# A change to a kernel

A Trainium2 kernel in raw Bass. Each change is traced through the code before it is run; then its result is given, and at the end why.

## The inputs

From the reference program:

~~~python
kernel_name = 'mk_rec_standalone_d1_rec_c916c6'
_drawn_inputs = setup_inputs
def setup_inputs(seed: int = 0):
    np.random.seed(seed)
    _w = jnp.asarray
    def _rec_inputs():
        import jax
        import jax.numpy as jnp
        _rk = jax.random.key(seed)
        r_embedded_features = -0.000611745 + 1.00059 * jax.random.normal(jax.random.fold_in(_rk, 1), (1024, 39, 16), jnp.float32)
        return r_embedded_features
    r_embedded_features = _rec_inputs()
    def _L0_rec_setup():
        import jax, jax.numpy as jnp
        import numpy as np
        B, F0, D = (4096, 39, 16)
        CIN = [128, 128, 128]
        def _cin_layer(X0, Xi, W, b):
            H = W.shape[0]
            F0_, Fi = (X0.shape[1], Xi.shape[1])
            Wr = W.reshape(H, F0_, Fi)
            return jnp.einsum('hjk,bjd,bkd->bhd', Wr, X0, Xi) + b[None, :, None]
        key = jax.random.key(seed)
        ks = jax.random.split(key, 4)
        x = jax.random.normal(ks[0], (B, F0, D), dtype=jnp.float32)
        fields = [F0] + CIN
        inp = {'embedded_features': x}
        for i in range(len(CIN)):
            cin = F0 * fields[i]
            cout = fields[i + 1]
            kw = jax.random.fold_in(ks[1], i)
            inp[f'W{i}'] = jax.random.normal(kw, (cout, cin), dtype=jnp.float32) / np.sqrt(cin)
            inp[f'b{i}'] = jnp.zeros((cout,), dtype=jnp.float32)
        return inp
    _L0_rec_all = _L0_rec_setup()
    _L0_rec_in = {k: v for k, v in _L0_rec_all.items() if k in ('W0', 'b0', 'W1', 'b1', 'W2', 'b2', )}
    del _L0_rec_all
    return {
        "r_embedded_features": r_embedded_features,
        "L0_rec_W0": _L0_rec_in["W0"],
        "L0_rec_b0": _L0_rec_in["b0"],
        "L0_rec_W1": _L0_rec_in["W1"],
        "L0_rec_b1": _L0_rec_in["b1"],
        "L0_rec_W2": _L0_rec_in["W2"],
        "L0_rec_b2": _L0_rec_in["b2"],
    }
def setup_inputs(seed=0):
    import zlib
    import numpy as np
    out = dict(_drawn_inputs(seed))
    spreads = {'L0_rec_b0': (0.0, 0.1), 'L0_rec_b1': (0.0, 0.1), 'L0_rec_b2': (0.0, 0.1)}
    factors = {}
    for name, (base, spread) in spreads.items():
        noise = np.random.default_rng([zlib.crc32(name.encode()), seed]).standard_normal(out[name].shape)
        drawn = base * np.exp(spread * noise) if base else spread * noise
        out[name] = jnp.asarray(drawn.astype(out[name].dtype))
    for name, factor in factors.items():
        out[name] = (out[name] * factor).astype(out[name].dtype)
    return out
~~~

## The kernel

This version passes the check below.

~~~python
from contextlib import ExitStack
import concourse.bass as bass
import numpy as np
from concourse import mybir
P = 128
BATCH, FIELDS, EMB = 1024, 39, 16
HID = 128
COLS = BATCH * EMB
TILE_B = P // EMB
STEP = 512
TILES = STEP // P
NSTEPS = COLS // STEP
PER_TRIP = 4
TRIPS = NSTEPS // PER_TRIP
TRIP_TILES = PER_TRIP * TILES
TRIP_B = TRIP_TILES * TILE_B
COPIES = P // FIELDS
ROWS = COPIES * FIELDS
SHIFTS = (FIELDS + 1) // 2
GROUPS = -(-SHIFTS // COPIES)
CJ = 4
CHUNKS = -(-FIELDS // CJ)
JX = FIELDS + 1
ACT_CHUNKS = tuple(range(0, CHUNKS, 2))
DVE_CHUNKS = tuple(range(1, CHUNKS, 2))
NA = len(ACT_CHUNKS)
ND = sum(min(CJ, FIELDS - CJ * c) for c in DVE_CHUNKS)
BANKS = 4
FORM_AT = [4 * g for g in range(GROUPS)]
ROUND_AT = [r + 1 for r in FORM_AT]
LOW_AT = [r + 2 for r in FORM_AT]
SUM_AT = [r + 6 for r in FORM_AT]
X1_AT = SUM_AT[-1] + 2
SPLIT_AT, PAIR_AT, SAVE_AT = 6, 2, 4
R_FROM, R_CHUNKS = CHUNKS + 6, 6
F32 = mybir.dt.float32
F32R = mybir.dt.float32r
ALU = mybir.AluOpType
ACT = mybir.ActivationFunctionType
AX_X = mybir.AxisListType.X
def fields_of(c):
    return slice(CJ * c, min(CJ * c + CJ, FIELDS))
def own_chunk(chunks, at):
    return min(t * CHUNKS + c for t in range(TILES) for c in chunks if t * CHUNKS + c >= at)
def act_through(tile, c):
    return NA * (tile + 1) + ACT_CHUNKS.index(c) + 1
def dve_through(tile, c):
    return ND * (tile + 1) + sum(fields_of(k).stop - fields_of(k).start for k in DVE_CHUNKS if k <= c)
def cin_kernel(nc, x_twice, x_rep, x_row, w0a, w0b, w1, w2, b0, b1, b2, out):
    with ExitStack() as ctx:
        def sb(name, shape, dt=F32):
            return ctx.enter_context(nc.sbuf_tensor(name, shape, dt))
        def psum(name, shape):
            return ctx.enter_context(nc.psum_tensor(name, shape, F32))
        def sem(name):
            return ctx.enter_context(nc.semaphore(name))
        y = [psum(f"y{b}", [P, CJ, HID]) for b in range(BANKS)]
        z = psum("z", [ROWS, STEP])
        x1_ps = psum("x1_ps", [P, STEP])
        pair_ps = psum("pair_ps", [P, TILE_B, JX])
        r_ps = psum("r_ps", [P, TRIP_B])
        w0_a = sb("w0_a", [ROWS, GROUPS, HID])
        w0_b = sb("w0_b", [ROWS, GROUPS, HID])
        w0_h = sb("w0_h", [ROWS, GROUPS, HID], F32R)
        w0_l = sb("w0_l", [ROWS, GROUPS, HID], F32R)
        w1_h = sb("w1_h", [P, FIELDS, HID], F32R)
        w1_l = sb("w1_l", [P, FIELDS, HID], F32R)
        w2_s = sb("w2_s", [P, FIELDS, HID])
        b0_s = sb("b0_s", [P, 1])
        b0_16 = sb("b0_16", [P, 1])
        b1_row = sb("b1_row", [P, HID])
        b2_s = sb("b2_s", [P, 1])
        b2_16 = sb("b2_16", [P, 1])
        xs = [sb(f"xs{p}", [ROWS, GROUPS, STEP]) for p in range(2)]
        xr = [sb(f"xr{p}", [ROWS, STEP]) for p in range(2)]
        xn = [sb(f"xn{p}", [P, TILES, JX]) for p in range(2)]
        xn_h = [sb(f"xn_h{p}", [P, TILES, JX], F32R) for p in range(2)]
        xn_l = [sb(f"xn_l{p}", [P, TILES, JX], F32R) for p in range(2)]
        diag_h = [sb(f"diag_h{p}", [P, TILES, TILE_B, JX], F32R) for p in range(2)]
        diag_l = [sb(f"diag_l{p}", [P, TILES, TILE_B, JX], F32R) for p in range(2)]
        x1_h = [sb(f"x1_h{p}", [P, STEP], F32R) for p in range(2)]
        x1_l = [sb(f"x1_l{p}", [P, STEP], F32R) for p in range(2)]
        z_h = [sb(f"z_h{p}", [ROWS, STEP], F32R) for p in range(2)]
        z_l = [sb(f"z_l{p}", [ROWS, STEP], F32R) for p in range(2)]
        acc_d = [sb(f"acc_d{p}", [P, 2, HID]) for p in range(2)]
        acc_a = [sb(f"acc_a{p}", [P, CJ, HID]) for p in range(2)]
        prod = [sb(f"prod{p}", [P, CJ, HID]) for p in range(NA - 1)]
        x2 = [sb(f"x2_{p}", [P, HID]) for p in range(2)]
        x2_h = [sb(f"x2_h{p}", [P, HID], F32R) for p in range(2)]
        x2_l = [sb(f"x2_l{p}", [P, HID], F32R) for p in range(2)]
        pair = sb("pair", [P, JX, TRIP_B])
        w1_f = pair[:, 0:FIELDS, :]
        out0 = sb("out0", [P, BATCH + STEP // EMB])
        out1 = sb("out1", [P, TRIP_B + BATCH])
        out2 = sb("out2", [P, TRIP_B + BATCH])
        s_w0_in = sem("s_w0_in")
        s_consts = sem("s_consts")
        s_w1 = [sem(f"s_w1_{q}") for q in range(CHUNKS)]
        s_w2 = sem("s_w2")
        s_x = [sem(f"s_x{p}") for p in range(2)]
        s_xn = [sem(f"s_xn{p}") for p in range(2)]
        s_diag = [sem(f"s_diag{p}") for p in range(2)]
        s_clear = sem("s_clear")
        s_w0 = sem("s_w0")
        s_w0h = sem("s_w0h")
        s_w0l = sem("s_w0l")
        s_w1h = sem("s_w1h")
        s_w1l = sem("s_w1l")
        s_ones = sem("s_ones")
        s_z = sem("s_z")
        s_zh = sem("s_zh")
        s_zl = sem("s_zl")
        s_sum0 = sem("s_sum0")
        s_x1h = sem("s_x1h")
        s_x1l = sem("s_x1l")
        s_out0 = sem("s_out0")
        s_y = [sem(f"s_y{b}") for b in range(BANKS)]
        s_dve = sem("s_dve")
        s_act = sem("s_act")
        s_chain = sem("s_chain")
        s_x2 = sem("s_x2")
        s_x2h = sem("s_x2h")
        s_x2l = sem("s_x2l")
        s_xnh = sem("s_xnh")
        s_xnl = sem("s_xnl")
        s_pair = sem("s_pair")
        s_pair_sb = sem("s_pair_sb")
        s_r = sem("s_r")
        s_out1 = sem("s_out1")
        s_out2 = sem("s_out2")
        s_last = sem("s_last")
        s_store = sem("s_store")
        block = ctx.enter_context(nc.Block())
        z_first = [z[:, :], y[0][0:ROWS, :, :].rearrange("p j h -> p (j h)")]
        LOW_AFTER = 2
        CHAIN = NA + 1
        XCOLS = x_twice.shape[1]
        X_LOADS, DIAG_LOADS = 16 * (COPIES + 1), 16 * 2 * TILE_B
        def filled(i, q):
            return PER_TRIP * TILES * CHUNKS // BANKS * i + q // BANKS + 1
        @block.sync
        def _(sp):
            def load_x(g, par):
                cols = bass.ds(g * STEP, STEP)
                for c in range(COPIES):
                    rows = x_twice[c:c + FIELDS, cols]
                    src = bass.AP(tensor=rows.tensor, offset=rows.offset,
                                  ap=[[XCOLS, FIELDS], [COPIES * XCOLS, GROUPS], [1, STEP]])
                    sp.dma_start(xs[par][c * FIELDS:(c + 1) * FIELDS, :, :], src).then_inc(s_x[par], 16)
                sp.dma_start(xr[par][:, :], x_rep[:, cols]).then_inc(s_x[par], 16)
            def load_xn(g, par):
                sp.dma_start(xn[par][:, :, :], x_row[bass.ds(g * P, P), :, :]).then_inc(s_xn[par], 16)
            def place_diag(g, par):
                sp.wait_ge(s_xnl, g + 1)
                for diag, parts in ((diag_h, xn_h), (diag_l, xn_l)):
                    for b in range(TILE_B):
                        rows = slice(b * EMB, (b + 1) * EMB)
                        sp.dma_start(diag[par][rows, :, b, :].bitcast(F32),
                                     parts[par][rows, :, :].bitcast(F32)).then_inc(s_diag[par], 16)
            for dst, src in ((w0_a, w0a), (w0_b, w0b)):
                sp.dma_start(dst[:, :, :].rearrange("p g m -> p (g m)"), src).then_inc(s_w0_in, 16)
            load_x(0, 0)
            sp.dma_start(b0_s[:, :], b0.rearrange("(h o) -> h o", o=1)).then_inc(s_consts, 16)
            sp.dma_start(b2_s[:, :], b2.rearrange("(h o) -> h o", o=1)).then_inc(s_consts, 16)
            sp.dma_start(b1_row[:, :], b1.rearrange("(o h) -> o h", o=1).to_broadcast([P, HID])).then_inc(s_consts, 16)
            load_xn(0, 0)
            w1_v = w1.rearrange("k (j h) -> k j h", h=HID)
            for q in range(CHUNKS):
                sp.dma_start(w1_f[:, fields_of(q), :], w1_v[:, fields_of(q), :]).then_inc(s_w1[q], 16)
            sp.dma_start(w2_s[:, :, :].rearrange("p j h -> p (j h)"), w2).then_inc(s_w2, 16)
            sp.wait_ge(s_clear, 4)
            place_diag(0, 0)
            with sp.Fori(0, TRIPS) as i:
                for a in range(PER_TRIP):
                    g, par = PER_TRIP * i + a + 1, (a + 1) % 2
                    sp.wait_ge(s_out0, g)
                    load_x(g, par)
                    sp.wait_ge(s_dve, TILES * ND * (g - 1) + ND)
                    sp.wait_ge(s_act, TILES * NA * (g - 1) + NA)
                    load_xn(g, par)
                    place_diag(g, par)
            sp.wait_ge(s_last, 1)
            sp.dma_start(out[0], out0[:, 0:BATCH]).then_inc(s_store, 16)
            sp.wait_ge(s_out1, TRIPS + 1)
            sp.dma_start(out[1], out1[:, TRIP_B:]).then_inc(s_store, 16)
            sp.wait_ge(s_out2, TRIPS + 2)
            sp.dma_start(out[2], out2[:, TRIP_B:]).then_inc(s_store, 16)
            sp.wait_ge(s_store, 48)
        @block.tensor
        def _(pe):
            def split_matmul(out_, w_h, w_l, m_h, m_l, start, stop):
                pe.matmul(out_, w_h, m_h, start=start, stop=False)
                pe.matmul(out_, w_h, m_l, start=False, stop=False)
                return pe.matmul(out_, w_l, m_h, start=False, stop=stop)
            def sum_products(g, odd, t):
                par = (odd + t) % 2
                pe.wait_ge(s_zl, GROUPS * g + t + 1)
                if t == 0:
                    pe.wait_ge(s_out0, g + 1)
                split_matmul(x1_ps[:, :], w0_h[:, t, :], w0_l[:, t, :], z_h[par][:, :], z_l[par][:, :],
                             t == 0, t == GROUPS - 1).then_inc(s_sum0, 1)
            def layer1(i, a, t, c):
                q = (a * TILES + t) * CHUNKS + c
                bank = q % BANKS
                tile, before = TRIP_TILES * i + (q - BANKS) // CHUNKS, (q - BANKS) % CHUNKS
                if before in ACT_CHUNKS:
                    pe.wait_ge(s_act, act_through(tile, before))
                else:
                    pe.wait_ge(s_dve, dve_through(tile, before))
                js, cols = fields_of(c), slice(t * P, t * P + P)
                split_matmul(y[bank][:, 0:js.stop - js.start, :], x1_h[a % 2][:, cols], x1_l[a % 2][:, cols],
                             w1_h[:, js, :], w1_l[:, js, :], True, True).then_inc(s_y[bank], 1)
            def pair_sums(tile, u):
                pe.wait_ge(s_x2l, tile + 3)
                pe.wait_ge(s_pair_sb, tile + 3)
                par, t = u // TILES % 2, u % TILES
                split_matmul(pair_ps[:, :, :], x2_h[u % 2][:, :], x2_l[u % 2][:, :],
                             diag_h[par][:, t, :, :], diag_l[par][:, t, :, :], True, True).then_inc(s_pair, 1)
            def layer2(i, js):
                if js.start == 0:
                    pe.wait_ge(s_pair_sb, TRIP_TILES * i + 3)
                    pe.wait_ge(s_out2, i + 1)
                for j in range(js.start, js.stop):
                    last = pe.matmul(r_ps[:, :], w2_s[:, j, :], pair[:, j, :],
                                     start=(j == 0), stop=(j == FIELDS - 1))
                if js.stop == FIELDS:
                    last.then_inc(s_r, 1)
            pe.wait_ge(s_w0h, 1)
            pe.wait_ge(s_w0l, 1)
            for t in range(GROUPS):
                sum_products(0, 0, t)
            pe.wait_ge(s_clear, 5)
            pe.wait_ge(s_w1h, CHUNKS)
            pe.wait_ge(s_w1l, CHUNKS)
            pe.wait_ge(s_w2, 16)
            with pe.Fori(0, TRIPS) as i:
                for a in range(PER_TRIP):
                    g = PER_TRIP * i + a + 1
                    pe.wait_ge(s_x1l, g)
                    for t in range(TILES):
                        u = a * TILES + t
                        for c in range(CHUNKS):
                            r = t * CHUNKS + c
                            if r in SUM_AT:
                                sum_products(g, a + 1, SUM_AT.index(r))
                            if c == PAIR_AT:
                                if t == 2:
                                    pe.wait_ge(s_diag[a % 2], DIAG_LOADS * (PER_TRIP // 2 * i + a // 2 + 1))
                                pair_sums(TRIP_TILES * i + u - 2, (u - 2) % TRIP_TILES)
                            n = u * CHUNKS + c - R_FROM
                            if 0 <= n < R_CHUNKS:
                                layer2(i, slice(n * FIELDS // R_CHUNKS, (n + 1) * FIELDS // R_CHUNKS))
                            layer1(i, a, t, c)
            pair_sums(TRIPS * TRIP_TILES - 2, TRIP_TILES - 2)
            pair_sums(TRIPS * TRIP_TILES - 1, TRIP_TILES - 1)
            layer2(TRIPS, slice(0, FIELDS))
        @block.scalar
        def _(act):
            def round_z(g, odd, t, z=z[:, :]):
                par = (odd + t) % 2
                act.wait_ge(s_z, GROUPS * g + t + 1)
                if not isinstance(g, int) or t > 1:
                    act.wait_ge(s_sum0, GROUPS * g + t - 1)
                act.activation(z_h[par][:, :], z, ACT.Copy).then_inc(s_zh, 1)
            def round_x1(g, par):
                act.wait_ge(s_sum0, GROUPS * g + GROUPS)
                act.activation(x1_h[par][:, :], x1_ps[:, :], ACT.Identity, bias=b0_s[:, 0:1]).then_inc(s_x1h, 1)
            def weigh(i, a, t, c):
                q = (a * TILES + t) * CHUNKS + c
                bank = q % BANKS
                tile = TRIP_TILES * i + a * TILES + t
                k = ACT_CHUNKS.index(c)
                if k == 0:
                    act.wait_ge(s_x2, tile + 1)
                    dst = acc_a[t % 2]
                else:
                    act.wait_ge(s_chain, CHAIN * tile + k)
                    dst = prod[k - 1]
                act.wait_ge(s_y[bank], filled(i, q))
                for s in range(CJ):
                    last = act.activation(dst[:, s, :], y[bank][:, s, :], ACT.Copy,
                                          scale=xn[a % 2][:, t, CJ * c + s:CJ * c + s + 1])
                last.then_inc(s_act, 1)
            def round_x2(tile, par):
                act.wait_ge(s_x2, tile + 3)
                act.activation(x2_h[par][:, :], x2[par][:, :], ACT.Copy).then_inc(s_x2h, 1)
            def round_xn(g, par, loads):
                act.wait_ge(s_xn[par], loads)
                act.activation(xn_h[par][:, :, :], xn[par][:, :, :], ACT.Copy).then_inc(s_xnh, 1)
            def save_pair(tile, u):
                act.wait_ge(s_pair, tile + 3)
                act.activation(pair[:, :, TILE_B * u:TILE_B * u + TILE_B],
                               pair_ps[:, :, :].rearrange("k b j -> k j b"), ACT.Copy).then_inc(s_pair_sb, 1)
            act.wait_ge(s_w0, 1)
            act.activation(w0_h[:, :, :], w0_a[:, :, :], ACT.Copy).then_inc(s_w0h, 1)
            act.activation(prod[-1][0:ROWS, 0, 0:2], w0_a[:, 0, 0:2], ACT.Copy).then_inc(s_act, NA)
            act.activation(prod[-1][0:ROWS, 1, 0:2], w0_a[:, 0, 0:2], ACT.Copy).then_inc(s_pair_sb, 1)
            act.wait_ge(s_consts, 3 * 16)
            for q in range(CHUNKS):
                if q < GROUPS:
                    round_z(0, 0, q, z_first[q % 2])
                if q == GROUPS:
                    round_x1(0, 0)
                act.wait_ge(s_w1[q], 16)
                act.activation(w1_h[:, fields_of(q), :], w1_f[:, fields_of(q), :], ACT.Copy).then_inc(s_w1h, 1)
            round_xn(0, 0, 16)
            act.wait_ge(s_w1l, CHUNKS)
            act.wait_ge(s_ones, 1)
            with act.Fori(0, TRIPS) as i:
                for a in range(PER_TRIP):
                    g = PER_TRIP * i + a + 1
                    act.wait_ge(s_xn[a % 2], 16 * (PER_TRIP // 2 * i + a // 2) + 16)
                    for t in range(TILES):
                        u = a * TILES + t
                        for c in ACT_CHUNKS:
                            r = t * CHUNKS + c
                            for k in range(GROUPS):
                                if r == own_chunk(ACT_CHUNKS, ROUND_AT[k]):
                                    round_z(g, a + 1, k)
                            if r == own_chunk(ACT_CHUNKS, X1_AT):
                                round_x1(g, (a + 1) % 2)
                            if c == SPLIT_AT:
                                round_x2(TRIP_TILES * i + u - 1, (u - 1) % 2)
                            if (t, c) == (2, 0):
                                round_xn(g, (a + 1) % 2, 16 * (PER_TRIP // 2 * i + (a + 1) // 2 + 1))
                            if c == SAVE_AT:
                                if u == 2:
                                    act.wait_ge(s_out1, i + 1)
                                save_pair(TRIP_TILES * i + u - 2, (u - 2) % TRIP_TILES)
                            weigh(i, a, t, c)
            round_x2(TRIPS * TRIP_TILES - 1, 1)
            save_pair(TRIPS * TRIP_TILES - 2, TRIP_TILES - 2)
            save_pair(TRIPS * TRIP_TILES - 1, TRIP_TILES - 1)
        @block.vector
        def _(dve):
            def form_z(g, par, t, z=z[:, :]):
                dve.tensor_tensor(z, xs[par][:, t, :], xr[par][:, :], ALU.mult).then_inc(s_z, 1)
            def low_z(g, odd, t, z=z[:, :]):
                par = (odd + t) % 2
                dve.wait_ge(s_zh, GROUPS * g + t + 1)
                dve.tensor_tensor(z_l[par][:, :], z, z_h[par][:, :].bitcast(F32),
                                  ALU.subtract).then_inc(s_zl, 1)
            def low_x1(g, par):
                dve.wait_ge(s_x1h, g + 1)
                dve.scalar_tensor_tensor(out=x1_l[par][:, :], in0=x1_ps[:, :], scalar=b0_s[:, 0:1],
                                         in1=x1_h[par][:, :].bitcast(F32), op0=ALU.add,
                                         op1=ALU.subtract).then_inc(s_x1l, 1)
                dve.tensor_reduce(out0[:, bass.ds(g * (STEP // EMB), STEP // EMB)],
                                  x1_ps[:, :].rearrange("h (b d) -> h b d", d=EMB), AX_X,
                                  ALU.add).then_inc(s_out0, 1)
            def low_xn(par):
                dve.tensor_tensor(xn_l[par][:, :, :], xn[par][:, :, :], xn_h[par][:, :, :].bitcast(F32),
                                  ALU.subtract).then_inc(s_xnl, 1)
            def weigh(i, a, t, c):
                q = (a * TILES + t) * CHUNKS + c
                bank = q % BANKS
                tile = TRIP_TILES * i + a * TILES + t
                done = dve_through(tile - 1, DVE_CHUNKS[-1])
                for s in range(fields_of(c).stop - fields_of(c).start):
                    x = xn[a % 2][:, t, CJ * c + s:CJ * c + s + 1]
                    f = CJ * DVE_CHUNKS.index(c) + s
                    acc = acc_d[t % 2][:, f % 2, :]
                    if f == 0:
                        dve.wait_ge(s_x2, tile + 1)
                    if s == 0:
                        dve.wait_ge(s_y[bank], filled(i, q))
                    if f > 1:
                        dve.wait_ge(s_dve, done + f - 1)
                    if f == 1:
                        step = dve.tensor_scalar(acc, y[bank][:, s, :], x, None, ALU.mult)
                    else:
                        step = dve.scalar_tensor_tensor(out=acc, in0=y[bank][:, s, :], scalar=x,
                                                        in1=acc if f else b1_row[:, :],
                                                        op0=ALU.mult, op1=ALU.add)
                    step.then_inc(s_dve, 1)
            def save_out1(i):
                dve.wait_ge(s_pair_sb, TRIP_TILES * i + 3)
                dve.tensor_scalar(out1[:, bass.ds(i * TRIP_B, TRIP_B)], pair[:, FIELDS, :], 1.0, None,
                                  ALU.mult).then_inc(s_out1, 1)
            def save_out2(i):
                dve.wait_ge(s_r, i + 1)
                dve.tensor_scalar(out2[:, bass.ds(i * TRIP_B, TRIP_B)], r_ps[:, :], b2_16[:, 0:1], None,
                                  ALU.add).then_inc(s_out2, 1)
            dve.memset(pair[:, FIELDS, :], 0.0).then_inc(s_ones, 1)
            dve.wait_ge(s_w0_in, 2 * 16)
            dve.tensor_tensor(w0_a[:, :, :], w0_a[:, :, :], w0_b[:, :, :], ALU.add).then_inc(s_w0, 1)
            dve.wait_ge(s_w0h, 1)
            dve.tensor_tensor(w0_l[:, :, :], w0_a[:, :, :], w0_h[:, :, :].bitcast(F32),
                              ALU.subtract).then_inc(s_w0l, 1)
            dve.wait_ge(s_consts, 3 * 16)
            dve.tensor_scalar(b0_16[:, :], b0_s[:, :], float(EMB), None, ALU.mult).then_inc(s_out0, 1)
            dve.tensor_scalar(b2_16[:, :], b2_s[:, :], float(EMB), None, ALU.mult).then_inc(s_out2, 1)
            dve.wait_ge(s_x[0], X_LOADS)
            form_z(0, 0, 0, z_first[0])
            for t in range(GROUPS):
                if t + 1 < GROUPS:
                    if t > 0:
                        dve.wait_ge(s_zl, t)
                    form_z(0, 0, t + 1, z_first[(t + 1) % 2])
                if t > 1:
                    dve.wait_ge(s_sum0, t - 1)
                low_z(0, 0, t, z_first[t % 2])
            low_x1(0, 0)
            dve.wait_ge(s_xnh, 1)
            low_xn(0)
            dve.memset(acc_d[1][:, 0, 0:2], 0.0).then_inc(s_dve, ND)
            dve.wait_ge(s_out2, 1)
            with dve.Fori(0, TRIPS) as i:
                for a in range(PER_TRIP):
                    g, par = PER_TRIP * i + a + 1, (a + 1) % 2
                    dve.wait_ge(s_xn[a % 2], 16 * (PER_TRIP // 2 * i + a // 2) + 16)
                    for t in range(TILES):
                        u = a * TILES + t
                        for c in DVE_CHUNKS:
                            r = t * CHUNKS + c
                            for k in range(GROUPS):
                                if r == own_chunk(DVE_CHUNKS, LOW_AT[k]):
                                    low_z(g, a + 1, k)
                            for k in range(GROUPS):
                                if r == own_chunk(DVE_CHUNKS, FORM_AT[k]):
                                    if k == 0:
                                        dve.wait_ge(s_x[par], X_LOADS * (PER_TRIP // 2 * i + (a + 1) // 2 + 1))
                                    dve.wait_ge(s_zl, GROUPS * g + k)
                                    form_z(g, par, k)
                            if r == own_chunk(DVE_CHUNKS, X1_AT + 1):
                                low_x1(g, par)
                            if (t, c) == (2, 3):
                                dve.wait_ge(s_xnh, g + 1)
                                low_xn(par)
                            if (u, c) == (1, 7):
                                save_out1(i)
                            if (u, c) == (2, 3):
                                save_out2(i)
                            weigh(i, a, t, c)
            dve.wait_ge(s_out0, NSTEPS + 2)
            dve.tensor_scalar(out0[:, 0:BATCH], out0[:, 0:BATCH], b0_16[:, 0:1], None, ALU.add).then_inc(s_last, 1)
            save_out1(TRIPS)
            save_out2(TRIPS)
        @block.gpsimd
        def _(pool):
            def add(out_, in0, in1, done):
                pool.wait_ge(s_chain, done)
                return pool.tensor_tensor(out_, in0, in1, ALU.add)
            def low_x2(tile, par):
                pool.wait_ge(s_x2h, tile + 2)
                pool.tensor_tensor(x2_l[par][:, :], x2[par][:, :], x2_h[par][:, :].bitcast(F32),
                                   ALU.subtract).then_inc(s_x2l, 1)
            for diag in diag_h + diag_l:
                pool.memset(diag[:, :, :, :].bitcast(F32), 0.0).then_inc(s_clear, 1)
            pool.memset(x2[1][:, :], 0.0).then_inc(s_x2, 2)
            pool.memset(x2_h[0][:, :].bitcast(F32), 0.0).then_inc(s_clear, 1)
            pool.memset(x2_l[0][:, :].bitcast(F32), 0.0).then_inc(s_x2l, 1)
            pool.memset(acc_a[1][:, 0, 0:2], 0.0).then_inc(s_chain, CHAIN)
            for q in range(CHUNKS):
                pool.wait_ge(s_w1h, q + 1)
                pool.tensor_tensor(w1_l[:, fields_of(q), :], w1_f[:, fields_of(q), :],
                                   w1_h[:, fields_of(q), :].bitcast(F32), ALU.subtract).then_inc(s_w1l, 1)
            with pool.Fori(0, TRIPS) as i:
                for u in range(TRIP_TILES):
                    tile, par = TRIP_TILES * i + u, u % 2
                    whole, half = acc_a[par][:, :, :], acc_a[par][:, 0:2, :]
                    chained = CHAIN * (tile + 1)
                    for k in range(NA - 1):
                        pool.wait_ge(s_act, act_through(tile, ACT_CHUNKS[k + 1]))
                        add(whole, whole, prod[k][:, :, :], chained + k).then_inc(s_chain, 1)
                        if k == LOW_AFTER:
                            low_x2(tile - 1, 1 - par)
                    add(half, half, acc_a[par][:, 2:4, :], chained + NA - 1).then_inc(s_chain, 1)
                    pool.wait_ge(s_dve, dve_through(tile, DVE_CHUNKS[-1]))
                    add(half, half, acc_d[par][:, :, :], chained + NA).then_inc(s_chain, 1)
                    add(x2[par][:, :], acc_a[par][:, 0, :], acc_a[par][:, 1, :],
                        chained + CHAIN).then_inc(s_x2, 1)
            low_x2(TRIPS * TRIP_TILES - 1, 1)
def kernel(r_embedded_features, L0_rec_W0, L0_rec_b0, L0_rec_W1, L0_rec_b1, L0_rec_W2, L0_rec_b2):
    import concourse.bacc as bacc
    from concourse.bass_utils import run_bass_kernel_spmd
    x = np.asarray(r_embedded_features)
    f32 = x.dtype
    padded = COLS + STEP
    columns = np.zeros((FIELDS, padded), f32)
    columns[:, :COLS] = x.transpose(1, 0, 2).reshape(FIELDS, COLS)
    x_twice = np.concatenate([columns, columns])
    x_rep = np.tile(columns, (COPIES, 1))
    x_row = np.zeros((NSTEPS + 1, P, TILES, JX), f32)
    x_row[:NSTEPS, :, :, :FIELDS] = x.transpose(0, 2, 1).reshape(NSTEPS, TILES, P, FIELDS).transpose(0, 2, 1, 3)
    x_row[:, :, :, FIELDS] = 1.0
    w0 = np.asarray(L0_rec_W0).reshape(HID, FIELDS, FIELDS)
    w0a = np.zeros((ROWS, GROUPS, HID), f32)
    w0b = np.zeros((ROWS, GROUPS, HID), f32)
    for shift in range(SHIFTS):
        t, c = divmod(shift, COPIES)
        for k in range(FIELDS):
            row, other = c * FIELDS + k, (k + shift) % FIELDS
            w0a[row, t] = w0[:, k, other]
            if shift:
                w0b[row, t] = w0[:, other, k]
    def by_k(w):
        return w.reshape(HID, FIELDS, HID).transpose(2, 1, 0).reshape(HID, FIELDS * HID)
    given = {
        "x_twice": x_twice, "x_rep": x_rep, "x_row": x_row.reshape((NSTEPS + 1) * P, TILES, JX),
        "w0a": w0a.reshape(ROWS, -1), "w0b": w0b.reshape(ROWS, -1),
        "w1": by_k(np.asarray(L0_rec_W1)), "w2": by_k(np.asarray(L0_rec_W2)),
        "b0": np.asarray(L0_rec_b0), "b1": np.asarray(L0_rec_b1), "b2": np.asarray(L0_rec_b2),
    }
    given = {name: np.ascontiguousarray(a) for name, a in given.items()}
    nc = bacc.Bacc("TRN2", target_bir_lowering=False, num_devices=1)
    aps = [nc.dram_tensor(name, a.shape, mybir.dt.from_np(a.dtype), kind="ExternalInput").ap()
           for name, a in given.items()]
    out = nc.dram_tensor("out", (3, HID, BATCH), F32, kind="ExternalOutput").ap()
    cin_kernel(nc, *aps, out)
    got = run_bass_kernel_spmd(nc, [given], core_ids=[0]).results[0]["out"]
    return got.transpose(2, 0, 1).reshape(BATCH, 3 * HID)
~~~

## The check

Each version is built for the chip and then run in the instruction-level simulator with its race detector on. The run must end, and the outputs must be finite and agree with the reference within bounds. A version can fail by a data race, a semaphore race, a deadlock, NaN or inf, wrong values, a read of memory that it has not written, or a refusal by the build. The simulator fills memory that was never written with NaN and refuses most reads of bytes that still belong to an earlier tile. The race detector takes semaphore waits and drains, with what follows from them, as order. Queue order serves between TensorE's matmuls and transposes, except in the row-tile case below; on another engine it does not order a compute instruction's write after an earlier compute instruction's read, whatever the distance. It also counts as data races, when nothing orders them, two engines on one PSUM bank and 32-partition quadrant, reads included; two matmuls from different row tiles of one tiling mode into one bank and quadrant; and two Pool instructions in which different Q7 cores both read or both write the same 16 partitions, the cores being counted from each operand's start partition. A wait on an engine's compute instruction covers its earlier compute instructions. Most reads of SBUF or PSUM bytes last written under another tensor's name are refused, padding included.

## Change 1, to the kernel above

~~~diff
--- before.py
+++ after.py
@@ -170,15 +170,18 @@
             sp.dma_start(w2_s[:, :, :].rearrange("p j h -> p (j h)"), w2).then_inc(s_w2, 16)
             sp.wait_ge(s_clear, 4)
             place_diag(0, 0)
+            load_x(1, 1)
             with sp.Fori(0, TRIPS) as i:
                 for a in range(PER_TRIP):
                     g, par = PER_TRIP * i + a + 1, (a + 1) % 2
-                    sp.wait_ge(s_out0, g)
-                    load_x(g, par)
+                    sp.wait_ge(s_out0, g + 1)
+                    load_x(g + 1, 1 - par)
                     sp.wait_ge(s_dve, TILES * ND * (g - 1) + ND)
                     sp.wait_ge(s_act, TILES * NA * (g - 1) + NA)
                     load_xn(g, par)
                     place_diag(g, par)
+            sp.wait_ge(s_x[(NSTEPS + 1) % 2], X_LOADS * (NSTEPS // 2 + 1))
+            sp.wait_ge(s_diag[NSTEPS % 2], DIAG_LOADS * (NSTEPS // 2 + 1))
             sp.wait_ge(s_last, 1)
             sp.dma_start(out[0], out0[:, 0:BATCH]).then_inc(s_store, 16)
             sp.wait_ge(s_out1, TRIPS + 1)
@@ -476,7 +479,7 @@
     from concourse.bass_utils import run_bass_kernel_spmd
     x = np.asarray(r_embedded_features)
     f32 = x.dtype
-    padded = COLS + STEP
+    padded = COLS + 2 * STEP
     columns = np.zeros((FIELDS, padded), f32)
     columns[:, :COLS] = x.transpose(1, 0, 2).reshape(FIELDS, COLS)
     x_twice = np.concatenate([columns, columns])
~~~

### Trace

1. The hunks, in order.
- `load_x(1, 1)` after `place_diag(0, 0)`: four DMAs into `xs[1]`, `xr[1]`, 64 on `s_x[1]`.
- Loop: the wait becomes `s_out0 >= g + 1`; the load becomes step `g + 1` into parity `1 - par`.
- After the loop: new waits on `s_x[1]` and `s_diag[0]`.
- Host: `padded` grows by one `STEP`, so `x_twice`, `x_rep` and `XCOLS` are 17408 columns wide.

2. Constants. NSTEPS = 32, TRIPS = 8, GROUPS = 7, CHUNKS = 10, ND = 4+4+4+4+3 = 19, NA = 5, X_LOADS = 64, DIAG_LOADS = 256. With `g = 4i + a + 1`, `par` = g % 2, so `1 - par` = (g+1) % 2 and step n still lands in `xs[n % 2]`.

3. `s_out0` values. `b0_16` gives 1; `low_x1(g)` raises it to g + 2 through its `tensor_reduce`. So `s_out0 >= g + 1` means `low_x1(g-1)` finished.

4. Does `load_x(g+1)` overwrite a buffer still being read? It writes parity (g+1) % 2, last holding step g-1. The only readers of `xs` and `xr` are `form_z` on VectorE. In DVE iteration g-1 the forms sit at r = 1, 5, ..., 25 and `low_x1` at `own_chunk(DVE_CHUNKS, 33)` = 33 (X1_AT = 30 + 2). The wait covers earlier VectorE instructions. For g = 1: value 2 is `low_x1(0, 0)`, after all seven prologue forms that read `xs[0]`. g = 17 waits for 18, loads step 18; g = 32 waits for 33, loads step 33. The forms also follow the wait for step g-1's full load, so the earlier DMA write is ordered too.

5. Prologue `load_x(1, 1)`: first write of `xs[1]`, `xr[1]`, first use of `s_x[1]`; its reader waits `X_LOADS * (0 + 1//2 + 1)` = 64 on `s_x[1]` at i = 0, a = 0. That is exactly its four DMAs.

6. Counts on `s_x`. Parity 0 carries steps 0, 2, ..., 32, parity 1 steps 1, ..., 33. DVE wait: a=1 (g=2) 128 on `s_x[0]`; a=2 (g=3) 128 on `s_x[1]`; a=3 (g=4) 192; i=7, a=3 (g=32) 64 × 17 = 1088. Each equals 64 × (g//2 + 1), the full count through step g.

7. Can a later load fill an earlier wait? The Trainium skill, DMA: Bandwidth & Descriptors, warns that with two loads in flight on one semaphore the later one's increments can satisfy the first wait. The next load on step g's semaphore is step g+2, issued in SP iteration g+1 after `s_out0 >= g + 2`, that is `low_x1(g)`, which follows DVE's `s_x[par]` wait for step g. For step 0, `s_x[0] >= 64` precedes `low_x1(0, 0)`, which gates step 2. One load per semaphore is in flight at each wait.

8. Deadlock? SP iteration g now needs `low_x1(g-1)` first. The old wait was `low_x1(g-2)`, followed by `s_dve >= 76(g-1) + 19`: with the ND prologue increment, all four tiles of DVE iteration g-1. `low_x1(g-1)` at r = 33 precedes the last `weigh` at r = 39 of that iteration, so the following wait already demands more. For g = 1, `s_dve >= 19` is the memset after `low_x1(0, 0)`. Step g now arrives one SP iteration earlier, and DMA issue blocks on nothing else. In the prologue `load_x(1, 1)` follows `s_xnl >= 1`, which depends only on step 0 data. No cycle forms.

9. Bounds of step 33: columns 16896 to 17407, inside 17408. Rows: c + 38 + 3 × 6 ≤ 58 < 78. The stride `COPIES * XCOLS` follows `x_twice.shape[1]` = 17408. Padding is host zeros; step 33 is never read. `x_row` still uses NSTEPS + 1 and `load_xn` keeps index g ≤ 32.

10. Tail wait on `s_x[33 % 2]` = `s_x[1]` for 64 × 17 = 1088. Odd steps 1 to 33 number 17: the final total, met only when every DMA lands. DVE's last wait there is g = 31, 64 × 16 = 1024, passed before step 33 issues (`s_out0 >= 33`, `low_x1(31)`).

11. Tail wait on `s_diag[0]` for 256 × 17 = 4352. `place_diag` at parity 0 runs for g = 0, 2, ..., 32: 17 calls of 16 DMAs × 16. Reachable, since `place_diag(32, 0)` needs `s_xnl >= 33`, given by DVE's `low_xn` in iteration 32. Both waits only delay stores; no other engine waits on SP afterwards. The values fall below `s_chain`'s 6 × 129 range only in part, but the issued increments on `s_diag[0]` already reach 4352 unchanged, and TensorE waits 256 × 16 = 4096 on it.

12. Values: every `form_z(g)` reads step g's columns in the same layout; the arithmetic is untouched, and no on-chip space is added.

13. Weighing. No race, cycle or out-of-range access emerged. The riskiest new access is `load_x(g + 1, 1 - par)` overwriting `xs`/`xr` behind step g-1's forms, closed by `sp.wait_ge(s_out0, g + 1)`, which also keeps `s_x` increments behind DVE's wait. The version is expected to pass.

Verdict before the run: it passes the check (chance of passing: 90 in 100).

### Result

The version passed the check.

## Why change 1 passed

A near version failed with a semaphore race:

~~~text
SemaphoreRace: The program ends on core 0 but no engine of the core is ordered after these semaphore increments. Wait for each on core 0 before the program ends (a plain Pool drain also waits for Pool's own DMAs):
  semaphore $114 s_x1: SP (I-270) (incremented it to 1040), SP (I-275) (incremented it to 1056), SP (I-280) (incremented it to 1072), SP (I-281) (incremented it to 1088)
~~~

From that version to this one:

~~~diff
--- before.py
+++ after.py
@@ -181,4 +181,6 @@
                     load_xn(g, par)
                     place_diag(g, par)
+            sp.wait_ge(s_x[(NSTEPS + 1) % 2], X_LOADS * (NSTEPS // 2 + 1))
+            sp.wait_ge(s_diag[NSTEPS % 2], DIAG_LOADS * (NSTEPS // 2 + 1))
             sp.wait_ge(s_last, 1)
             sp.dma_start(out[0], out0[:, 0:BATCH]).then_inc(s_store, 16)
~~~

The exposed place is the last load. In iteration g = 32, `load_x(g + 1, 1 - par)` fetches step 33 into `xs[1]` and `xr[1]`, which no `form_z` reads. VectorE's last wait on `s_x[1]` is 64 × 16 = 1024, at g = 31. The four later DMAs take the semaphore to 1040, 1056, 1072 and 1088, the values the message gives for I-270, I-275, I-280 and I-281.

The deciding rule comes from the message: some engine must be ordered after those increments before the program ends. `sp.wait_ge(s_x[(NSTEPS + 1) % 2], X_LOADS * (NSTEPS // 2 + 1))` waits for 64 × 17 = 1088 and supplies that order. `sp.wait_ge(s_store, 48)` did not. In the original kernel the last load was step 32, covered by VectorE's `s_x[par]` wait for 1088 on `s_x[0]`.

The printed message does not name `s_diag[0]`, and the original passes without that wait; no run of a version with the `s_x` wait alone is shown.

The overwrite of step g-1's buffers is ordered by `sp.wait_ge(s_out0, g + 1)`, met by `low_x1(g-1)`, which follows that step's seven `form_z` reads.

On a chip. No chip run of this version is shown, and a pass in the simulator leaves that open.

The trace in hindsight. Steps 4 and 7 closed the overwrite and the shared-semaphore risk; step 10 counted 1088 correctly but tested the wait for reachability, not need.

Step 11 is false twice. "Both waits only delay stores": the `s_x[1]` wait also orders step 33's four increments before the program ends, and the near version fails without the tail waits. "fall below `s_chain`'s 6 × 129 range only in part": that range is 774, and both 1088 and 4352 exceed it.

Step 9 noted that step 33 is never read without drawing the consequence, so step 13 omitted this risk. Step 8's clause that `s_xnl >= 1` "depends only on step 0 data" is too narrow: `low_xn(0)` waits for `round_xn(0, 0, 16)`, which ScalarE issues after its waits for `s_w0`, `s_consts` and every `s_w1[q]`. SP issues those loads before `load_x(1, 1)`, so the conclusion that no cycle forms stands. The result settles that the simulator accepts 1088 and 4352 as wait values.

To carry over. When a prefetch moves one step further ahead in a raw Bass loop, check whether the last load still has a consumer that waits on its semaphore. If it has none, look for a wait for the semaphore's full final count before the program ends.
